# A change to a kernel

A Trainium2 kernel in raw Bass. Each change is traced through the code before it is run; then its result is given, and at the end why.

## The inputs

From the reference program:

~~~python
kernel_name = 'mk_seq_postln_d1_jaxref_r4_20a0b9'
_drawn_inputs = setup_inputs
def setup_inputs(seed: int=0):
    np.random.seed(seed)
    _w = jnp.asarray
    def _L0_attn_setup():
        import jax, jax.numpy as jnp
        import numpy as np
        HIDDEN = 512
        KEY = 512
        EPS = 1e-05
        key = jax.random.key(seed)
        k1, k2, k3 = jax.random.split(key, 3)
        B, S = (4, 512)
        x = jax.random.normal(k1, (B, S, HIDDEN), dtype=jnp.float32)
        bq = 1.0 / np.sqrt(HIDDEN)
        qkv = jax.random.uniform(k2, (HIDDEN, KEY * 3), minval=-bq, maxval=bq, dtype=jnp.float32)
        bo = 1.0 / np.sqrt(KEY)
        o_proj = jax.random.uniform(k3, (KEY, HIDDEN), minval=-bo, maxval=bo, dtype=jnp.float32)
        gamma = jnp.ones((HIDDEN,), dtype=jnp.float32)
        beta = jnp.zeros((HIDDEN,), dtype=jnp.float32)
        return {'x': x, 'qkv': qkv, 'o_proj': o_proj, 'gamma': gamma, 'beta': beta}
    _L0_attn_in = _L0_attn_setup()
    def _L0_ffn_setup():
        import jax, jax.numpy as jnp
        import numpy as np
        TOP_K = 2
        key = jax.random.key(seed)
        ks = jax.random.split(key, 5)
        B, S, D, INTER, E = (4, 512, 512, 512, 8)
        x = jax.random.normal(ks[0], (B, S, D), dtype=jnp.float32)
        w1 = jax.random.normal(ks[1], (INTER, D), dtype=jnp.float32) * (1.0 / np.sqrt(D))
        w3 = jax.random.normal(ks[2], (INTER, INTER), dtype=jnp.float32) * (1.0 / np.sqrt(INTER))
        w2 = jax.random.normal(ks[3], (D, INTER), dtype=jnp.float32) * (1.0 / np.sqrt(INTER))
        wr = jax.random.normal(ks[4], (E, D), dtype=jnp.float32) * (1.0 / np.sqrt(D))
        return {'x': x, 'w1': w1, 'w3': w3, 'w2': w2, 'wr': wr}
    _L0_ffn_in = _L0_ffn_setup()
    _d = {'L0_attn_x': _L0_attn_in['x'], 'L0_attn_qkv': _L0_attn_in['qkv'], 'L0_attn_o_proj': _L0_attn_in['o_proj'], 'L0_attn_gamma': _L0_attn_in['gamma'], 'L0_attn_beta': _L0_attn_in['beta'], 'L0_ffn_w1': _L0_ffn_in['w1'], 'L0_ffn_w3': _L0_ffn_in['w3'], 'L0_ffn_w2': _L0_ffn_in['w2'], 'L0_ffn_wr': _L0_ffn_in['wr']}
    _x0 = _d['L0_attn_x']
    _d['L0_attn_x'] = jax.random.normal(jax.random.fold_in(jax.random.key(seed), 1), (4, 2048, 512), dtype=_x0.dtype)
    del _x0
    return _d
def setup_inputs(seed=0):
    import zlib
    import numpy as np
    out = dict(_drawn_inputs(seed))
    spreads = {'L0_attn_gamma': (1.0, 0.6), 'L0_attn_beta': (0.0, 0.504)}
    factors = {'L0_attn_qkv': 3.067, 'L0_attn_o_proj': 2.912, 'L0_ffn_w1': 8.0, 'L0_ffn_wr': 8.0}
    for name, (base, spread) in spreads.items():
        noise = np.random.default_rng([zlib.crc32(name.encode()), seed]).standard_normal(out[name].shape)
        drawn = base * np.exp(spread * noise) if base else spread * noise
        out[name] = jnp.asarray(drawn.astype(out[name].dtype))
    for name, factor in factors.items():
        out[name] = (out[name] * factor).astype(out[name].dtype)
    return out
~~~

## The kernel

This version passes the check below. Parts that the changes do not touch are left out, as marked.

~~~python
from contextlib import ExitStack
import concourse.bass as bass
from concourse import mybir
from concourse.alu_op_type import AluOpType as ALU
F32 = mybir.dt.float32
F32R = mybir.dt.float32r
BF16 = mybir.dt.bfloat16
U32 = mybir.dt.uint32
ACT = mybir.ActivationFunctionType
AX = mybir.AxisListType
P = 128
D = 512
DC = D // P
EPS = 1e-5
MASKED = -3.0e38
E = 8
TOP_K = 2
DMA = 16
def attention_mlp(nc, x, wq_t, wk_t, wv_t, wo, gamma, beta, w1_t, w3_t, w2_t, wr_t, out):
    B, S = 4, x.shape[0] // 4
    TILES = S // P
    GROUP = 4
    GROUPS = TILES // GROUP
    SCALE = float(D) ** -0.5
    def chunks(t):
        return t // GROUP + 1
    def key_start(t, c):
        return GROUP * P * c - (P if c == chunks(t) - 1 and t % GROUP == 0 and t else 0)
    def width(t, c):
        return (key_start(t, c + 1) if c + 1 < chunks(t) else (t + 1) * P) - key_start(t, c)
    SLOTS = 4
    USES = TILES // SLOTS
    ROW_SCALARS = 6 * 8
    BEFORE = [sum(chunks(u) for u in range(t)) for t in range(TILES + 1)]
    CHUNKS = BEFORE[TILES]
    x1_scratch = nc.dram_tensor("x1_scratch", [B * S, D], F32, kind="Internal").ap()
    xn_scratch = nc.dram_tensor("xn_scratch", [B * S, D], F32, kind="Internal").ap()
    with ExitStack() as whole:
        def sb(name, shape, dt=F32, ctx=whole):
            return ctx.enter_context(nc.sbuf_tensor(name, shape, dt))
        def sem(name):
            return whole.enter_context(nc.semaphore(name))
        psum = whole.enter_context(nc.psum_tensor("psum", [P, 8, 512], F32))
# ... lines 44 to 93 left out
        ATTN = 6
        XBANK = 7
# ... lines 96 to 99 left out
        PARTS = (slice(0, 1), slice(1, DC))
# ... lines 101 to 137 left out
        x_rstd = sem("x_rstd")
        x_shift = sem("x_shift")
        variance_ready = sem("variance_ready")
        rstd_ready = sem("rstd_ready")
        shift_ready = sem("shift_ready")
        own = sem("own")
        PAIRS = TILES // 2
        FIRST_PAIRS = 5
        EARLY = (2, 3, 4)
        PEELED = 2
        WARMING = 14
        XUNITS = 4
        def turn_bank(n):
            return TURN0 + n % 2
        TURNS = []
        for t in range(TILES):
            if t < GROUP:
                TURNS.append(("v", t))
            if t % GROUP == GROUP - 1 and t + 1 < TILES:
                TURNS += [("v", t + 1 + j) for j in range(GROUP)]
            TURNS += [("p", t, c) for c in range(chunks(t))]
        def turn_use(t, c):
            return TURNS.index(("p", t, c))
        def v_use(tile):
            return TURNS.index(("v", tile))
        NG = B * S // (GROUP * P)
# ... lines 164 to 209 left out
        LOGIT = 4
        LOGIT_T = 5
        ACC = 7
        FINAL = 6
# ... lines 214 to 253 left out
        def fold_bank(n):
            return n if n < 7 else 3
        def h2_bank(n):
            return (n + 2) % 4
        def split_product(pe, bank, ws, w_lo, ms, m_lo_, first, last, n=512):
            o = psum[:, bank, 0:n]
            pe.matmul(o, ws, ms, start=first, stop=False, skip_group_check=True)
            pe.matmul(o, w_lo, ms, start=False, stop=False, skip_group_check=True)
            return pe.matmul(o, ws, m_lo_, start=False, stop=last, skip_group_check=True)
        QUADRANTS, LANES = 4, 32
        LOADS = QUADRANTS * DMA
        def load_x1(engine, slot, first_row):
            rows_of = x1_scratch[bass.ds(first_row, GROUP * P), :].rearrange("(t j) (c q i) -> q j c t i", j=LANES, q=QUADRANTS, i=LANES)
            for q in range(QUADRANTS):
                engine.dma_start(x1_in[q * LANES:(q + 1) * LANES, slot].rearrange("j c (t i) -> j c t i", i=LANES),
                                 rows_of[q]).then_inc(x1_loaded[slot], DMA)
        def x_pair(n, first):
            if first and n in EARLY:
                return xt_a[:, n - 1, 2 * GROUP * P:4 * GROUP * P].rearrange("p (s d) -> p s d", s=2)
            return xin[:]
        def pair_rows(dram, b, pair):
            return dram[bass.ds(b * S + 2 * pair * P, 2 * P), :].rearrange("(s p) d -> p s d", p=P)
        def stored(b, pair):
            return (b * PAIRS + pair - 1) * DMA
        def second_half(g):
            return 2 * (g + 2) + 1
        def first_half(g):
            return 2 * (g + 3)
        def ahead(b, pair, last):
            if pair < PAIRS:
                return b, pair
            return None if last else (b + 1, pair - PAIRS)
        def columns(g):
            return slice(GROUP * g * P, GROUP * (g + 1) * P)
# ... lines 288 to 291 left out
        def _(sp):
# ... lines 293 to 305 left out
            def store_x1(b, t):
                sp.wait_ge(x1_ready, b * TILES + t + 1)
                sp.dma_start(x1_scratch[bass.ds(b * S + t * P, P), :], tok[:, t % SLOTS, :]).then_inc(x1_stored[t % SLOTS], DMA)
            def store_out(b, t):
                sp.wait_ge(out_ready, 1 + b * TILES + t + 1)
                sp.dma_start(out[bass.ds(b * S + t * P, P), :], tok[:, t % SLOTS, :]).then_inc(out_stored[t % SLOTS], DMA)
            def store_xn(b, pair, first=False):
                sp.wait_ge(x_normed, b * PAIRS + pair + 1)
                sp.dma_start(pair_rows(xn_scratch, b, pair), x_pair(pair, first)).then_inc(xn_stored, DMA)
            def load_x(b, pair):
                sp.dma_start(xin[:], pair_rows(x, b, pair)).then_inc(x_loaded, DMA)
            def load_xq(b, g):
                rows_of = xn_scratch[bass.ds(b * S + g * (GROUP * P), GROUP * P), :].rearrange("(t j) (c q i) -> q j c t i", j=LANES, q=QUADRANTS, i=LANES)
                for c in range(DC):
                    for q in range(QUADRANTS):
                        sp.dma_start(xt_b[q * LANES:(q + 1) * LANES, c, columns(g)].rearrange("j (t i) -> j t i", i=LANES),
                                     rows_of[q][:, c]).then_inc(xq_loaded[g % 2], DMA)
            def tile(b, t, last=False, before=True):
                g, k = t // GROUP, t % GROUP
                slot = t % SLOTS
                sp.wait_ge(out_stored[slot], 1 + (b * USES + t // SLOTS) * DMA)
                sp.dma_start(tok[:, slot, :], x[bass.ds(b * S + t * P, P), :]).then_inc(res_loaded[slot], DMA)
                if t == TILES - 1 and not last:
                    sp.wait_ge(scores_ready, b * CHUNKS + BEFORE[t] + 1)
                    load_xq(b + 1, 0)
                normed = None
                if k == 0 and (g or before):
                    normed = ahead(b, first_half(g - 1), last) if g else (b, first_half(-1))
                if k == GROUP - 1:
                    normed = ahead(b, second_half(g), last)
                if normed:
                    store_xn(*normed)
                if t >= 2:
                    store_x1(b, t - 2)
                elif before:
                    store_x1(b - 1, TILES + t - 2)
                if t >= 3:
                    store_out(b, t - 3)
                elif before:
                    store_out(b - 1, TILES + t - 3)
                if normed:
                    sp.wait_ge(xn_stored, stored(*normed))
                    to_load = ahead(b, first_half(g) if k else second_half(g), last)
                    if to_load:
                        load_x(*to_load)
                if k == GROUP - 1:
                    if g + 2 < GROUPS:
                        sp.wait_ge(scores_ready, b * CHUNKS + 1)
                        load_xq(b, g + 2)
                    elif g + 2 > GROUPS and not last:
                        sp.wait_ge(scores_ready, b * CHUNKS + BEFORE[t] + 2)
                        load_xq(b + 1, g + 2 - GROUPS)
# ... lines 358 to 397 left out
        def _(pool):
# ... lines 399 to 411 left out
            def scale_and_shift(a, z, rooted, roots_before, done):
                o = slice(0, z - a)
                pool.tensor_tensor(var_eps[:, a:z], meanvar[:, a:z, 1], eps[:, o], ALU.add).then_inc(rooted, 1)
                pool.tensor_tensor(minus_mean[:, a:z], meanvar[:, a:z, 0], minus_one[:, o], ALU.mult).then_inc(rooted, 1)
                pool.wait_ge(rooted, roots_before + 2)
                pool.tensor_tensor(rstd[:, a:z], var_eps[:, a:z], minus_half[:, o], ALU.pow).then_inc(rooted, 1)
                pool.wait_ge(rooted, roots_before + 3)
                pool.tensor_tensor(shift[:, a:z], minus_mean[:, a:z], rstd[:, a:z], ALU.mult).then_inc(done, 1)
            def norm_x(b, pair):
                n = b * PAIRS + pair
                pool.wait_ge(x_variance, n + 1)
                scale_and_shift(2, 4, x_rstd, n * 3, x_shift)
            def norm_behind(b, t, a=0, z=2):
                n = b * TILES + t
                pool.wait_ge(variance_ready, n + 1)
                if z == 2:
                    pool.wait_ge(out_ready, 1 + n - 1)
                scale_and_shift(a, z, rstd_ready, n * 3, shift_ready)
            def tile(b, t, last=False, before=True):
                g, k = t // GROUP, t % GROUP
                pool.wait_ge(res_loaded[t % SLOTS], (b * USES + t // SLOTS + 1) * DMA)
                y = tok[:, t % SLOTS, :]
                pool.tensor_tensor(y, y, y, ALU.add).then_inc(res_doubled, 1)
                if k == GROUP - 1 and ahead(b, first_half(g), last):
                    norm_x(*ahead(b, first_half(g), last))
                if t:
                    norm_behind(b, t - 1, z=2 if before or t > 1 else 1)
                elif before:
                    norm_behind(b - 1, TILES - 1)
                if t == 0 and not before:
                    norm_x(b, EARLY[2])
                if k == 1 and ahead(b, second_half(g), last):
                    norm_x(*ahead(b, second_half(g), last))
            def batch(b, last):
                for t in range(PEELED, TILES):
                    tile(b, t, last)
                if not last:
                    for t in range(PEELED):
                        tile(b + 1, t)
            for pair in range(FIRST_PAIRS - 1):
                norm_x(0, pair)
            for t in range(PEELED):
                tile(0, t, before=False)
            with pool.Fori(0, B - 1) as b:
                batch(b, False)
# ... lines 457 to 473 left out
            def exp(i):
                pool.wait_ge(logits_shifted, i + 1)
                pool.tensor_tensor(expo[:], euler[:], shifted[:], ALU.pow).then_inc(exp_ready, 1)
# ... lines 477 to 483 left out
        def _(act):
            def weights_to_hi(pair, chunks_=range(DC)):
                for c in chunks_:
                    for i in (2 * pair, 2 * pair + 1):
                        act.wait_ge(weights_loaded[i][min(c, 1)], DMA)
                        act.activation(raw_hi[i][:, c, :], raw[i][:, c, :], ACT.Copy).then_inc(weights_hi, 1)
            def fold_to_hi(pair):
                for n in range(pair * DC, (pair + 1) * DC):
                    act.wait_ge(fold_done, n + 1)
                    act.activation((m_hi, wvo_hi)[pair][:, n % DC, :], psum[:, fold_bank(n), :], ACT.Copy).then_inc(fold_hi, 1)
            def load_x(pair):
                act.dma_start(xin[:], pair_rows(x, 0, pair)).then_inc(x_loaded, DMA)
            def turn_x(u, then_load=None):
                act.wait_ge(x_turned, u + 1)
                at = slice(2 * (u // 2) * P, 2 * (u // 2 + 1) * P)
                for k in range(2):
                    c = 2 * (u % 2) + k
                    last = act.activation(xt_b[:, c, at], psum[:, XBANK, 256 * k:256 * (k + 1)],
                                          ACT.Identity, bias=beta_sb[:, c:c + 1], scale=gamma_sb[:, c:c + 1])
                last.then_inc(affine_ready, 1)
                if then_load:
                    load_x(then_load)
            def affine_x(b, g, c):
                act.wait_ge(xq_turned, (b * GROUPS + g - 1) * DC + c + 1)
                act.activation(xt_b[:, c, columns(g)], xt_a[:, c, columns(g)],
                               ACT.Identity, bias=beta_sb[:, c:c + 1], scale=gamma_sb[:, c:c + 1]).then_inc(affine_ready, 1)
            def project_g(b, g):
                for j in range(DC):
                    act.wait_ge(g_projected, b * (GROUPS * DC) + g * DC + j + 1)
                    act.activation(g_hi[:, j, :], psum[:, j, :], ACT.Copy).then_inc(g_hi_ready, 1)
            def normalise(slot, o, y):
                return act.activation(o, y, ACT.Identity, bias=shift[:, slot:slot + 1], scale=rstd[:, slot:slot + 1])
            def norm_x(b, pair, first=False):
                act.wait_ge(x_shift, b * PAIRS + pair + 1)
                y = x_pair(pair, first)
                normalise(2, y[:, 0, :], y[:, 0, :])
                normalise(3, y[:, 1, :], y[:, 1, :]).then_inc(x_normed, 1)
            def norm_behind(b, t, slots=(0, 1)):
                act.wait_ge(shift_ready, 1 + b * TILES + t + 1)
                if 0 in slots:
                    y = tok[:, t % SLOTS, :]
                    normalise(0, y, y).then_inc(x1_ready, 1)
                if 1 in slots:
                    slot = (t - 1) % SLOTS
                    act.wait_ge(x1_stored[slot], (b * USES + (t - 1) // SLOTS + 1) * DMA)
                    y = tok[:, slot, :]
                    normalise(1, y, y).then_inc(out_ready, 1)
            def project_v(b, tile):
                act.wait_ge(v_projected, b * TILES + tile + 1)
                act.activation(v_hi[:, tile, :], psum[:, turn_bank(v_use(tile)), :], ACT.Copy).then_inc(v_hi_ready, 1)
            def exp(b, t, c):
                if c == 0:
                    act.wait_ge(bias_ready, b * TILES + t + 1)
                w, at = width(t, c), key_start(t, c)
                if t:
                    overlap = [u for u in range(chunks(t - 1)) if key_start(t - 1, u) < at + w]
                    act.wait_ge(probs_turned, 1 + b * CHUNKS + BEFORE[t - 1] + overlap[-1] + 1)
                act.activation(probs[:, at:at + w], psum[:, c, 0:w], ACT.Exp, bias=bias[:, t % 2:t % 2 + 1],
                               scale=SCALE, accum_out=sums4[:, t % 2, c:c + 1]).then_inc(probs_ready, 1)
            def exp_first(b):
                act.wait_ge(bias_ready, (b + 1) * TILES + 1)
                act.wait_ge(probs_turned, 1 + b * CHUNKS + BEFORE[TILES - 1] + 1)
                w = width(0, 0)
                act.activation(probs[:, 0:w], psum[:, 0, 0:w], ACT.Exp, bias=bias[:, 0:1],
                               scale=SCALE, accum_out=sums4[:, 0, 0:1]).then_inc(probs_ready, 1)
            def turn_probs(b, t, c):
                n = BEFORE[t] + c
                act.wait_ge(probs_turned, 1 + b * CHUNKS + n + 1)
                act.wait_ge(pv_done, 1 + b * CHUNKS + max(n - 1, 0))
                w = width(t, c)
                act.activation(pt_hi[:, n % 2, 0:w], psum[:, turn_bank(turn_use(t, c)), 0:w], ACT.Copy).then_inc(pt_hi_ready, 1)
            def load_w13(j):
                for n in (j, j + 1):
                    w = (w1_t, w3_t)[n // DC]
                    act.dma_start(xin[:, n % 2, :], w[n % DC * P:(n % DC + 1) * P, :]).then_inc(w13_loaded[n % 2], DMA)
            def split_w13(j):
                for n in (j, j + 1):
                    act.wait_ge(w13_loaded[n % 2], (n // 2 + 1) * DMA)
                    act.activation((w1_hi, w3_hi)[n // DC][:, n % DC, :], xin[:, n % 2, :], ACT.Copy).then_inc(w13_hi, 1)
            def tile(b, t, last=False, before=True):
                g, k = t // GROUP, t % GROUP
                more = g + 1 < GROUPS
                n_next = chunks(t + 1) if t + 1 < TILES else 0
                turn_probs(b, t, 0)
                if chunks(t) > 1:
                    turn_probs(b, t, 1)
                if t == 1 and not before:
                    norm_x(b, EARLY[2], first=True)
                if k == 2 and ahead(b, second_half(g), last):
                    norm_x(*ahead(b, second_half(g), last))
                if more and k == 2:
                    affine_x(b, g + 1, 2)
                    affine_x(b, g + 1, 3)
                if t == TILES - 1 and not last:
                    affine_x(b + 1, 0, 2)
                    affine_x(b + 1, 0, 3)
                for c in range(max(chunks(t), n_next)):
                    if c >= 2 and c < chunks(t):
                        turn_probs(b, t, c)
                    if c < n_next:
                        exp(b, t + 1, c)
                    if t == 0 and before:
                        norm_behind(b - 1, TILES - 2)
                    if c == 0 and t + 1 < GROUP:
                        project_v(b, t + 1)
                    if c == 2 and t == TILES - 1 and not last:
                        project_g(b + 1, 0)
                if k == GROUP - 1 and ahead(b, first_half(g), last):
                    norm_x(*ahead(b, first_half(g), last))
                if t and not (t == TILES - 1 and not last):
                    norm_behind(b, t - 1, (0, 1) if before or t > 1 else (0,))
                if more and k == 1:
                    affine_x(b, g + 1, 0)
                    affine_x(b, g + 1, 1)
                if t == TILES - 2 and not last:
                    affine_x(b + 1, 0, 0)
                    affine_x(b + 1, 0, 1)
                if more and k == 2:
                    project_v(b, GROUP * (g + 1))
                    project_g(b, g + 1)
                    for j in range(1, GROUP):
                        project_v(b, GROUP * (g + 1) + j)
                if t == TILES - 1 and not last:
                    exp_first(b)
                    project_v(b + 1, 0)
                if t == 0 and before:
                    norm_behind(b - 1, TILES - 1)
                from_tile = TILES - 1 - GROUP
                if last and from_tile <= t < TILES - 1:
                    split_w13(2 * (t - from_tile))
                if last and from_tile - 1 <= t < TILES - 2:
                    if t >= from_tile:
                        act.wait_ge(w13_split, 2 * (t - from_tile) + 2)
                    else:
                        act.wait_ge(xn_stored, stored(B - 1, PAIRS - 1))
                    load_w13(2 * (t - from_tile) + 2)
                if last and t == TILES - 2:
                    act.wait_ge(scores_ready, B * CHUNKS)
                    act.dma_start(wr_raw[:], wr_t.rearrange("(c p) n -> p c n", p=P)).then_inc(wr_loaded, DMA)
            def batch(b, last):
                for t in range(PEELED, TILES):
                    tile(b, t, last)
                if not last:
                    for t in range(PEELED):
                        tile(b + 1, t)
            load_x(0)
            weights_to_hi(0, range(1))
            norm_x(0, 0)
            weights_to_hi(0, range(1, 2))
            act.wait_ge(affine_loaded, 2 * DMA)
            turn_x(0)
            weights_to_hi(0, range(2, 3))
            turn_x(1, then_load=1)
            weights_to_hi(0, range(3, DC))
            weights_to_hi(1)
            fold_to_hi(0)
            norm_x(0, 1)
            turn_x(2)
            turn_x(3, then_load=FIRST_PAIRS)
            fold_to_hi(1)
            norm_x(0, EARLY[0], first=True)
# ... lines 645 to 653 left out
            def round_x1(i, c):
                act.wait_ge(x1_turned, i * DC + c + 1)
                act.activation(x1t_hi[:, c, :], x1t_f[:, c, :], ACT.Copy).then_inc(x1t_hi_ready, 1)
            def silu(bank, n, hi, done):
                act.activation(act_f[:, n % 2, :], psum[:, bank, :], ACT.Silu)
                act.activation(hi, psum[:, bank, :], ACT.Silu).then_inc(done, 1)
            def group(i, last):
# ... lines 661 to 670 left out
                for n in range(GROUP):
# ... lines 672 to 675 left out
                    if n < 2:
                        act.wait_ge(h1_ready, i * 4 + 3 + n)
                    else:
                        act.wait_ge(h2_ready, 1 + i * 4 + n - 1)
                        act.wait_ge(gated, i * 4 + n)
# ... lines 681 to 694 left out
        def _(dve):
            def carry_wait():
                dve.memset(unused[:], 0.0)
            def weights_to_lo(pair, chunks_=range(DC)):
                for c in chunks_:
                    for k in range(2):
                        i = 2 * pair + k
                        dve.wait_ge(weights_hi, pair * 2 * DC + 2 * c + k + 1)
                        dve.tensor_tensor(raw_lo[i][:, c, :], raw[i][:, c, :], raw_hi[i][:, c, :], ALU.subtract).then_inc(weights_split, 1)
            def fold_to_lo(pair, blocks=range(DC)):
                hi, lo = ((m_hi, m_lo), (wvo_hi, wvo_lo))[pair]
                for n in [pair * DC + block for block in blocks]:
                    dve.wait_ge(fold_hi, n + 1)
                    dve.tensor_tensor(lo[:, n % DC, :], psum[:, fold_bank(n), :], hi[:, n % DC, :], ALU.subtract).then_inc(fold_split, 1)
            FIRST_OWN = FIRST_PAIRS + 1 + 8
            OWN = PAIRS + TILES + TILES * 3 + (TILES - GROUP)
            count, last_own = [0], [0]
            at_batch = [0]
            def mine(instruction):
                instruction.then_inc(own, 1)
                count[0] += 1
                dve.wait_ge(own, at_batch[0] * OWN + count[0])
            def statistics(rows_of, a, z, requested):
                for s in range(a, z):
                    done = dve.bn_stats(stats[:, s, :], rows_of(s))
                mine(done)
                carry_wait()
                for s in range(a, z):
                    done = dve.bn_aggr(meanvar[:, s, :], stats[:, s, :])
                done.then_inc(requested, 1)
            def norm_x(b, pair, first=False):
                if first and pair in EARLY:
                    dve.wait_ge(x_early_loaded[pair - EARLY[0]], DMA)
                else:
                    dve.wait_ge(x_loaded, (pair + 1) * DMA if first else (b * PAIRS + pair - 2) * DMA)
                if not first or pair:
                    dve.wait_ge(x_normed, b * PAIRS + pair)
                y = x_pair(pair, first)
                statistics(lambda s: y[:, s - 2, :], 2, 4, x_variance)
            def split_first_x(u):
                at = slice(2 * (u // 2) * P, 2 * (u // 2 + 1) * P)
                c = slice(2 * (u % 2), 2 * (u % 2) + 2)
                dve.wait_ge(affine_ready, 1 + u + 1)
                dve.tensor_copy(xt_hi[:, c, at], xt_b[:, c, at]).then_inc(xt_hi_ready, 1)
                dve.wait_ge(xt_hi_ready, u + 1)
                dve.tensor_tensor(xt_lo[:, c, at], xt_b[:, c, at], xt_hi[:, c, at], ALU.subtract).then_inc(xt_ready, 1)
            def turn_x(b, g, c):
                dve.wait_ge(xq_loaded[g % 2], (2 * b + (g + 1) // 2) * DC * LOADS)
                dve.transpose(xt_a[:, c, columns(g)], xt_b[:, c, columns(g)]).then_inc(xq_turned, 1)
            def split_x(b, g, c):
                n = (b * GROUPS + g) * XUNITS + c + 1
                dve.wait_ge(affine_ready, 1 + n)
                dve.tensor_copy(xt_hi[:, c, columns(g)], xt_b[:, c, columns(g)]).then_inc(xt_hi_ready, 1)
                dve.wait_ge(xt_hi_ready, n)
                dve.tensor_tensor(xt_lo[:, c, columns(g)], xt_b[:, c, columns(g)], xt_hi[:, c, columns(g)],
                                  ALU.subtract).then_inc(xt_ready, 1)
            def split_g(b, g):
                for j in range(DC):
                    dve.wait_ge(g_hi_ready, b * (GROUPS * DC) + g * DC + j + 1)
                    dve.tensor_tensor(g_lo[:, j, :], psum[:, j, :], g_hi[:, j, :], ALU.subtract).then_inc(g_ready, 1)
            def split_v(b, tile):
                dve.wait_ge(v_hi_ready, b * TILES + tile + 1)
                dve.tensor_tensor(v_lo[:, tile, :], psum[:, turn_bank(v_use(tile)), :], v_hi[:, tile, :],
                                  ALU.subtract).then_inc(v_ready, 1)
            def split_probs(b, t, c):
                n, w = BEFORE[t] + c, width(t, c)
                dve.wait_ge(pt_hi_ready, b * CHUNKS + n + 1)
                dve.tensor_tensor(pt_lo[:, n % 2, 0:w], psum[:, turn_bank(turn_use(t, c)), 0:w],
                                  pt_hi[:, n % 2, 0:w], ALU.subtract).then_inc(pt_ready, 1)
            def chunk_max(b, t, c):
                dve.wait_ge(scores_ready, b * CHUNKS + BEFORE[t] + c + 1)
                return dve.tensor_reduce((rowmax if chunks(t) == 1 else rowmax4)[:, c:c + 1], psum[:, c, 0:width(t, c)], AX.X, ALU.max)
            def row_bias(b, t):
                mine(chunk_max(b, t, chunks(t) - 1))
                if chunks(t) > 1:
                    mine(dve.tensor_reduce(rowmax[:], rowmax4[:, 0:chunks(t)], AX.X, ALU.max))
                dve.tensor_scalar(bias[:, t % 2:t % 2 + 1], rowmax[:], -SCALE, None, ALU.mult).then_inc(bias_ready, 1)
            def row_sum(b, t):
                dve.wait_ge(probs_ready, 1 + b * CHUNKS + BEFORE[t + 1])
                mine(dve.tensor_reduce(rowsum[:], sums4[:, t % 2, 0:chunks(t)], AX.X, ALU.add))
                mine(dve.reciprocal(rinv[:, t % 2:t % 2 + 1], rowsum[:]))
            def residual(b, t):
                dve.wait_ge(pv_done, 1 + b * CHUNKS + BEFORE[t + 1])
                dve.wait_ge(res_doubled, b * TILES + t + 1)
                y = tok[:, t % SLOTS, :]
                dve.scalar_tensor_tensor(out=y, in0=psum[:, ATTN, :], scalar=rinv[:, t % 2:t % 2 + 1], in1=y,
                                         op0=ALU.mult, op1=ALU.add).then_inc(attn_read, 1)
            def norm_behind(b, t, a=0, z=2):
                if z == 2:
                    dve.wait_ge(shift_ready, 1 + b * TILES + t)
                    dve.wait_ge(x1_ready, b * TILES + t)
                if a == 0:
                    dve.wait_ge(attn_read, 1 + b * TILES + t + 1)
                statistics(lambda s: tok[:, (t - s) % SLOTS, :], a, z, variance_ready)
            def split_w13(j):
                for n in (j, j + 1):
                    dve.wait_ge(w13_hi, n + 1)
                    dve.tensor_tensor((w1_lo, w3_lo)[n // DC][:, n % DC, :], xin[:, n % 2, :], (w1_hi, w3_hi)[n // DC][:, n % DC, :],
                                      ALU.subtract).then_inc(w13_split, 1)
            def tile(b, t, last=False, before=True):
                g, k = t // GROUP, t % GROUP
                more = g + 1 < GROUPS
                if t:
                    residual(b, t - 1)
                if t + 1 < TILES:
                    for c in range(chunks(t + 1) - 1):
                        chunk_max(b, t + 1, c)
                split_probs(b, t, 0)
                if t + 1 < TILES:
                    row_bias(b, t + 1)
                row_sum(b, t)
                if chunks(t) > 1:
                    split_probs(b, t, 1)
                if more and k == 1:
                    for c in range(DC):
                        turn_x(b, g + 1, c)
                if more and k == 2:
                    split_x(b, g + 1, 0)
                    split_x(b, g + 1, 1)
                if t == TILES - 1 and not last:
                    split_x(b + 1, 0, 2)
                if k == GROUP - 1 and ahead(b, first_half(g), last):
                    norm_x(*ahead(b, first_half(g), last))
                if t:
                    norm_behind(b, t - 1, z=2 if before or t > 1 else 1)
                elif before:
                    norm_behind(b - 1, TILES - 1)
                if t + 1 < GROUP:
                    split_v(b, t + 1)
                if t == TILES - 1 and not last:
                    split_x(b + 1, 0, 3)
                if t == TILES - 1 and last:
                    dve.wait_ge(x1_loaded[0], LOADS)
                    turn_x1(0, 0)
                    turn_x1(0, 1)
                if chunks(t) > 2:
                    split_probs(b, t, 2)
                if t == TILES - 1 and last:
                    turn_x1(0, 2)
                    turn_x1(0, 3)
                if t == TILES - 1 and not last:
                    split_g(b + 1, 0)
                if chunks(t) > 3:
                    split_probs(b, t, 3)
                if t == TILES - 1 and last:
                    split_wr()
                if t == TILES - 2 and not last:
                    for c in range(DC):
                        turn_x(b + 1, 0, c)
                    split_x(b + 1, 0, 0)
                    split_x(b + 1, 0, 1)
                if more and k == 2:
                    split_x(b, g + 1, 2)
                    split_x(b, g + 1, 3)
                    split_v(b, GROUP * (g + 1))
                    split_g(b, g + 1)
                    for j in range(1, GROUP):
                        split_v(b, GROUP * (g + 1) + j)
                if t == 0 and not before:
                    norm_x(b, EARLY[2], first=True)
                if k == 1 and ahead(b, second_half(g), last):
                    norm_x(*ahead(b, second_half(g), last))
                from_tile = TILES - 1 - GROUP
                if last and from_tile <= t < TILES - 1:
                    split_w13(2 * (t - from_tile))
            def batch(b, last):
                at_batch[0] = b
                count[0] = FIRST_OWN
                for t in range(PEELED, TILES):
                    tile(b, t, last)
                if last:
                    split_first_x1()
                    residual(b, TILES - 1)
                    norm_behind(b, TILES - 1)
                    last_own[0] = count[0]
                else:
                    row_bias(b + 1, 0)
                    residual(b, TILES - 1)
                    split_v(b + 1, 0)
                    for t in range(PEELED):
                        tile(b + 1, t)
                    assert count[0] == FIRST_OWN + OWN
            def split_wr():
                dve.wait_ge(zeros_ready, 4)
                dve.wait_ge(wr_loaded, DMA)
                dve.tensor_copy(wr_s[:, :, 0:E], wr_raw[:]).then_inc(wr_hi, 1)
                dve.wait_ge(wr_hi, 1)
                dve.tensor_tensor(wr_s[:, :, E:2 * E], wr_raw[:], wr_s[:, :, 0:E], ALU.subtract).then_inc(wr_split, 1)
            def turn_x1(slot, c):
                dve.transpose(x1t_f[:, c, :], x1_in[:, slot, c, :]).then_inc(x1_turned, 1)
            def split_first_x1():
                for c in range(DC):
                    dve.wait_ge(x1t_hi_ready, c + 1)
                    dve.tensor_tensor(x1t_lo[:, c, :], x1t_f[:, c, :], x1t_hi[:, c, :], ALU.subtract).then_inc(x1t_ready, 1)
            norm_x(0, 0, first=True)
            weights_to_lo(0, range(2))
            split_first_x(0)
# ... lines 892 to 894 left out
            weights_to_lo(1, range(1))
            norm_x(0, 1, first=True)
            fold_to_lo(0, range(2))
            weights_to_lo(1, range(1, 2))
            fold_to_lo(0, range(2, DC))
            weights_to_lo(1, range(2, DC))
            split_first_x(2)
            norm_x(0, EARLY[0], first=True)
            split_first_x(3)
            fold_to_lo(1)
            norm_x(0, EARLY[1], first=True)
            split_g(0, 0)
            row_bias(0, 0)
            split_v(0, 0)
            for t in range(PEELED):
                tile(0, t, before=False)
            assert count[0] == FIRST_OWN
            with dve.Fori(0, B - 1) as b:
                batch(b, False)
            batch(B - 1, True)
            dve.wait_ge(iota_ready, 1)
            ROUTE = 15
            def group(i, last, parity, loads):
                count = [0]
                def mine(instruction):
                    instruction.then_inc(rown, 1)
                    count[0] += 1
                    dve.wait_ge(rown, i * ROUTE + count[0])
                def spread(a):
                    return a.unsqueeze(2).to_broadcast([P, GROUP, E])
                def split_x1(c):
                    dve.wait_ge(x1t_hi_ready, (i + 1) * DC + c + 1)
                    dve.tensor_tensor(x1t_lo[:, c, :], x1t_f[:, c, :], x1t_hi[:, c, :], ALU.subtract).then_inc(x1t_ready, 1)
                def split_h2(n):
                    dve.wait_ge(h2_hi_ready, 1 + i * 4 + n + 1)
                    dve.tensor_tensor(h2_lo[:, n % 2, :], act_f[:, n % 2, :], h2_hi[:, n % 2, :], ALU.subtract).then_inc(h2_ready, 1)
                def split_h1(n):
                    dve.wait_ge(h1_hi_ready, 1 + i * 4 + n + 1)
                    dve.tensor_tensor(h1_lo[:, n, :], act_f[:, n % 2, :], h1_hi[:, n, :], ALU.subtract).then_inc(h1_ready, 1)
# ... lines 934 to 1007 left out
        def _(pe):
            def fold_weights(pair, c, blocks):
                a, w = 2 * pair, 2 * pair + 1
                pe.wait_ge(weights_split, pair * 2 * DC + 2 * c + 2)
                for n in blocks:
# ... lines 1013 to 1017 left out
                    if c == DC - 1:
                        last.then_inc(fold_done, 1)
            def turn_x(u):
                if u % 2 == 0:
                    pe.wait_ge(x_normed, u // 2 + 1)
                pe.wait_ge(affine_ready, 1 + u)
                for k in range(2):
                    c = 2 * (u % 2) + k
                    for tile in range(2):
                        at = 256 * k + P * tile
                        last = pe.transpose(psum[:, XBANK, at:at + P], xin[:, tile, c * P:(c + 1) * P], ident[:])
                last.then_inc(x_turned, 1)
            def project_g(b, g, first=False):
                pe.wait_ge(probs_ready, 1 + b * CHUNKS + BEFORE[GROUP * g])
                at = slice(GROUP * g * P, GROUP * (g + 1) * P)
                for half in range(2):
                    pe.wait_ge(xt_ready, 1 + b * (GROUPS * XUNITS) + g * XUNITS + (3 + half if first else 2 + 2 * half))
                    for j in range(DC):
                        if first and half == 0 and j in (0, DC - 1):
                            pe.wait_ge(fold_split, (1 if j == 0 else 2) * DC)
                        cols = slice(j * P, (j + 1) * P)
                        for c in (2 * half, 2 * half + 1):
                            last = split_product(pe, j, m_hi[:, c, cols], m_lo[:, c, cols],
                                                 xt_hi[:, c, at], xt_lo[:, c, at], c == 0, c == DC - 1)
                        if half == 1:
                            last.then_inc(g_projected, 1)
            def project_v(b, tile):
                n = v_use(tile)
                free_turn_bank(b, n)
                if tile % GROUP == 0 and tile:
                    pe.wait_ge(xt_ready, 1 + (b * GROUPS + tile // GROUP + 1) * XUNITS)
                at = slice(tile * P, (tile + 1) * P)
                for c in range(DC):
                    last = split_product(pe, turn_bank(n), xt_hi[:, c, at], xt_lo[:, c, at],
                                         wvo_hi[:, c, :], wvo_lo[:, c, :], c == 0, c == DC - 1)
                last.then_inc(v_projected, 1)
            def free_turn_bank(b, n):
                if n < 2:
                    pe.wait_ge(pt_ready, 1 + b * CHUNKS)
                elif TURNS[n - 2][0] == "v":
                    pe.wait_ge(v_ready, b * TILES + TURNS[n - 2][1] + 1)
                else:
                    _, t, c = TURNS[n - 2]
                    pe.wait_ge(pt_ready, 1 + b * CHUNKS + BEFORE[t] + c + 1)
            def score(b, t, c):
                pe.wait_ge(probs_ready, 1 + b * CHUNKS + (min(BEFORE[t - 1] + c + 1, BEFORE[t]) if t else 0))
                w = width(t, c)
                q = slice(t % GROUP * P, (t % GROUP + 1) * P)
                keys = slice(key_start(t, c), key_start(t, c) + w)
                for k in range(DC):
                    if c == 0 and t % GROUP == 0:
                        pe.wait_ge(g_ready, b * (GROUPS * DC) + (t // GROUP) * DC + k + 1)
                    last = split_product(pe, c, g_hi[:, k, q], g_lo[:, k, q], xt_hi[:, k, keys], xt_lo[:, k, keys],
                                         k == 0, k == DC - 1, w)
                    if k == 0 and c == chunks(t) - 1:
                        pe.matmul(psum[:, c, w - P:w], ident_bf[:], mask_bf[:], start=False, stop=False, skip_group_check=True)
                last.then_inc(scores_ready, 1)
            def turn_probs(b, t, c):
                n = turn_use(t, c)
                pe.wait_ge(probs_ready, 1 + b * CHUNKS + BEFORE[t] + c + 1)
                free_turn_bank(b, n)
                for k in range(width(t, c) // P):
                    last = pe.transpose(psum[:, turn_bank(n), k * P:(k + 1) * P],
                                        probs[:, key_start(t, c) + k * P:key_start(t, c) + (k + 1) * P], ident[:])
                last.then_inc(probs_turned, 1)
            def attend(b, t, c):
                n = BEFORE[t] + c
                if c == 0:
                    pe.wait_ge(attn_read, 1 + b * TILES + t)
                    if t < GROUP or t % GROUP == 0:
                        pe.wait_ge(v_ready, b * TILES + (t + 1 if t < GROUP else t + GROUP))
                pe.wait_ge(pt_ready, 1 + b * CHUNKS + n + 1)
                blocks = width(t, c) // P
                for k in range(blocks):
                    at = slice(k * P, (k + 1) * P)
                    key = key_start(t, c) // P + k
                    last = split_product(pe, ATTN, pt_hi[:, n % 2, at], pt_lo[:, n % 2, at], v_hi[:, key, :], v_lo[:, key, :],
                                         key == 0, c == chunks(t) - 1 and k == blocks - 1)
                last.then_inc(pv_done, 1)
            def tile(b, t, last=False, before=True):
                g, k = t // GROUP, t % GROUP
                more = g + 1 < GROUPS
                if t + 1 < TILES:
                    for c in range(chunks(t + 1) - 1):
                        score(b, t + 1, c)
                turn_probs(b, t, 0)
                if t + 1 < TILES:
                    score(b, t + 1, chunks(t + 1) - 1)
                if t + 1 < GROUP:
                    project_v(b, t + 1)
                for c in range(chunks(t)):
                    if c + 1 < chunks(t):
                        turn_probs(b, t, c + 1)
                    attend(b, t, c)
                    if c == 1 and t == TILES - 1 and not last:
                        project_g(b + 1, 0)
                    if c == 2 and t == TILES - 1 and not last:
                        score(b + 1, 0, 0)
                if more and k == 2:
                    project_v(b, GROUP * (g + 1))
                    project_g(b, g + 1)
                    for j in range(1, GROUP):
                        project_v(b, GROUP * (g + 1) + j)
            def batch(b, last):
                for t in range(PEELED, TILES):
                    tile(b, t, last)
                if not last:
                    project_v(b + 1, 0)
                    for t in range(PEELED):
                        tile(b + 1, t)
            pe.wait_ge(consts_ready, 3)
            for _ in range(WARMING):
                pe.matmul(psum[:, XBANK, 0:P], ident[:], ident[:], start=True, stop=True)
            fold_weights(0, 0, (0, 1))
            turn_x(0)
            fold_weights(0, 0, (2, 3))
            turn_x(1)
            for c in range(1, DC):
                fold_weights(0, c, range(DC))
            for c in range(2):
                fold_weights(1, c, range(DC - 1))
            turn_x(2)
            for c in range(2, DC):
                fold_weights(1, c, range(DC - 1))
            turn_x(3)
            for c in range(DC):
                fold_weights(1, c, (DC - 1,))
# ... lines 1145 to 1151 left out
            batch(B - 1, True)
            def gate(i, n, before=False):
                if n == 0:
                    pe.wait_ge(gates_ready, 2 * i + 2)
                pe.wait_ge(h2_ready, 1 + i * 4 + (0 if before else n + 1))
                pe.matmul(psum[:, ACC, :], gates_s[:, n, :], h2_hi[:, n % 2, :], start=False, stop=False, skip_group_check=True)
                pe.matmul(psum[:, ACC, :], gates_s[:, n, :], h2_lo[:, n % 2, :], start=False, stop=False, skip_group_check=True).then_inc(gated, 1)
# ... lines 1159 to 1212 left out
def kernel(L0_attn_x, L0_attn_qkv, L0_attn_o_proj, L0_attn_gamma, L0_attn_beta, L0_ffn_w1, L0_ffn_w3, L0_ffn_w2, L0_ffn_wr):
# ... lines 1214 to 1233 left out
    args = [nc.dram_tensor(k, a.shape, mybir.dt.from_np(a.dtype), kind="ExternalInput").ap() for k, a in arrays.items()]
    out = nc.dram_tensor("out_dram", arrays["in_x"].shape, F32, kind="ExternalOutput").ap()
# ... lines 1236 to 1239 left out
~~~

## The check

Each version is built for the chip and then run in the instruction-level simulator with its race detector on. The run must end, and the outputs must be finite and agree with the reference within bounds. A version can fail by a data race, a semaphore race, a deadlock, NaN or inf, wrong values, a read of memory that it has not written, or a refusal by the build. The simulator fills memory that was never written with NaN and refuses most reads of bytes that still belong to an earlier tile.

## Change 1, to the kernel above

~~~diff
--- before.py
+++ after.py
@@ -144,7 +144,7 @@
         PAIRS = TILES // 2
         FIRST_PAIRS = 5
         EARLY = (2, 3, 4)
-        PEELED = 2
+        PEELED = 2 * GROUP
         WARMING = 14
         XUNITS = 4
         def turn_bank(n):
@@ -440,7 +440,7 @@
                     norm_behind(b - 1, TILES - 1)
                 if t == 0 and not before:
                     norm_x(b, EARLY[2])
-                if k == 1 and ahead(b, second_half(g), last):
+                if k == 2 and ahead(b, second_half(g), last):
                     norm_x(*ahead(b, second_half(g), last))
             def batch(b, last):
                 for t in range(PEELED, TILES):
@@ -564,16 +564,12 @@
                 g, k = t // GROUP, t % GROUP
                 more = g + 1 < GROUPS
                 n_next = chunks(t + 1) if t + 1 < TILES else 0
-                turn_probs(b, t, 0)
+                if t != TILES - 1:
+                    turn_probs(b, t, 0)
                 if chunks(t) > 1:
                     turn_probs(b, t, 1)
                 if t == 1 and not before:
                     norm_x(b, EARLY[2], first=True)
-                if k == 2 and ahead(b, second_half(g), last):
-                    norm_x(*ahead(b, second_half(g), last))
-                if more and k == 2:
-                    affine_x(b, g + 1, 2)
-                    affine_x(b, g + 1, 3)
                 if t == TILES - 1 and not last:
                     affine_x(b + 1, 0, 2)
                     affine_x(b + 1, 0, 3)
@@ -588,18 +584,23 @@
                         project_v(b, t + 1)
                     if c == 2 and t == TILES - 1 and not last:
                         project_g(b + 1, 0)
+                if t == TILES - 2:
+                    turn_probs(b, TILES - 1, 0)
                 if k == GROUP - 1 and ahead(b, first_half(g), last):
                     norm_x(*ahead(b, first_half(g), last))
                 if t and not (t == TILES - 1 and not last):
                     norm_behind(b, t - 1, (0, 1) if before or t > 1 else (0,))
-                if more and k == 1:
-                    affine_x(b, g + 1, 0)
-                    affine_x(b, g + 1, 1)
+                if more and (k == 0 and g or t == 1 and not before):
+                    for c in range(DC):
+                        affine_x(b, g + 1, c)
                 if t == TILES - 2 and not last:
                     affine_x(b + 1, 0, 0)
                     affine_x(b + 1, 0, 1)
+                    norm_x(*ahead(b, second_half(g), last))
                 if more and k == 2:
                     project_v(b, GROUP * (g + 1))
+                    if ahead(b, second_half(g), last):
+                        norm_x(*ahead(b, second_half(g), last))
                     project_g(b, g + 1)
                     for j in range(1, GROUP):
                         project_v(b, GROUP * (g + 1) + j)
@@ -608,6 +609,8 @@
                     project_v(b + 1, 0)
                 if t == 0 and before:
                     norm_behind(b - 1, TILES - 1)
+                    for c in range(DC):
+                        affine_x(b, 1, c)
                 from_tile = TILES - 1 - GROUP
                 if last and from_tile <= t < TILES - 1:
                     split_w13(2 * (t - from_tile))
@@ -706,9 +709,8 @@
                 for n in [pair * DC + block for block in blocks]:
                     dve.wait_ge(fold_hi, n + 1)
                     dve.tensor_tensor(lo[:, n % DC, :], psum[:, fold_bank(n), :], hi[:, n % DC, :], ALU.subtract).then_inc(fold_split, 1)
-            FIRST_OWN = FIRST_PAIRS + 1 + 8
             OWN = PAIRS + TILES + TILES * 3 + (TILES - GROUP)
-            count, last_own = [0], [0]
+            count, first_own, last_own = [0], [0], [0]
             at_batch = [0]
             def mine(instruction):
                 instruction.then_inc(own, 1)
@@ -799,18 +801,16 @@
                 if t + 1 < TILES:
                     for c in range(chunks(t + 1) - 1):
                         chunk_max(b, t + 1, c)
-                split_probs(b, t, 0)
+                if t != TILES - 1:
+                    split_probs(b, t, 0)
                 if t + 1 < TILES:
                     row_bias(b, t + 1)
                 row_sum(b, t)
                 if chunks(t) > 1:
                     split_probs(b, t, 1)
-                if more and k == 1:
-                    for c in range(DC):
-                        turn_x(b, g + 1, c)
-                if more and k == 2:
-                    split_x(b, g + 1, 0)
-                    split_x(b, g + 1, 1)
+                if more and k == 2 and g:
+                    split_x(b, g + 1, 2)
+                    split_x(b, g + 1, 3)
                 if t == TILES - 1 and not last:
                     split_x(b + 1, 0, 2)
                 if k == GROUP - 1 and ahead(b, first_half(g), last):
@@ -836,6 +836,8 @@
                     split_g(b + 1, 0)
                 if chunks(t) > 3:
                     split_probs(b, t, 3)
+                if t == TILES - 2:
+                    split_probs(b, TILES - 1, 0)
                 if t == TILES - 1 and last:
                     split_wr()
                 if t == TILES - 2 and not last:
@@ -843,23 +845,28 @@
                         turn_x(b + 1, 0, c)
                     split_x(b + 1, 0, 0)
                     split_x(b + 1, 0, 1)
+                    norm_x(*ahead(b, second_half(g), last))
+                if more and (k == 0 and g or t == 1 and not before):
+                    for c in range(DC):
+                        turn_x(b, g + 1, c)
+                if more and k == 1:
+                    for c in range(2 if g else DC):
+                        split_x(b, g + 1, c)
                 if more and k == 2:
-                    split_x(b, g + 1, 2)
-                    split_x(b, g + 1, 3)
                     split_v(b, GROUP * (g + 1))
+                    if ahead(b, second_half(g), last):
+                        norm_x(*ahead(b, second_half(g), last))
                     split_g(b, g + 1)
                     for j in range(1, GROUP):
                         split_v(b, GROUP * (g + 1) + j)
                 if t == 0 and not before:
                     norm_x(b, EARLY[2], first=True)
-                if k == 1 and ahead(b, second_half(g), last):
-                    norm_x(*ahead(b, second_half(g), last))
                 from_tile = TILES - 1 - GROUP
                 if last and from_tile <= t < TILES - 1:
                     split_w13(2 * (t - from_tile))
             def batch(b, last):
                 at_batch[0] = b
-                count[0] = FIRST_OWN
+                count[0] = first_own[0]
                 for t in range(PEELED, TILES):
                     tile(b, t, last)
                 if last:
@@ -870,10 +877,12 @@
                 else:
                     row_bias(b + 1, 0)
                     residual(b, TILES - 1)
+                    for c in range(DC):
+                        turn_x(b + 1, 1, c)
                     split_v(b + 1, 0)
                     for t in range(PEELED):
                         tile(b + 1, t)
-                    assert count[0] == FIRST_OWN + OWN
+                    assert count[0] == first_own[0] + OWN
             def split_wr():
                 dve.wait_ge(zeros_ready, 4)
                 dve.wait_ge(wr_loaded, DMA)
@@ -908,7 +917,7 @@
             split_v(0, 0)
             for t in range(PEELED):
                 tile(0, t, before=False)
-            assert count[0] == FIRST_OWN
+            first_own[0] = count[0]
             with dve.Fori(0, B - 1) as b:
                 batch(b, False)
             batch(B - 1, True)
@@ -1100,7 +1109,8 @@
                 if t + 1 < TILES:
                     for c in range(chunks(t + 1) - 1):
                         score(b, t + 1, c)
-                turn_probs(b, t, 0)
+                if t != TILES - 1:
+                    turn_probs(b, t, 0)
                 if t + 1 < TILES:
                     score(b, t + 1, chunks(t + 1) - 1)
                 if t + 1 < GROUP:
@@ -1108,6 +1118,8 @@
                 for c in range(chunks(t)):
                     if c + 1 < chunks(t):
                         turn_probs(b, t, c + 1)
+                    elif t == TILES - 2:
+                        turn_probs(b, TILES - 1, 0)
                     attend(b, t, c)
                     if c == 1 and t == TILES - 1 and not last:
                         project_g(b + 1, 0)
~~~

### Trace

1. Hunks in order.
- `PEELED` 2 → 8: loop split on pool, ACT, DVE, PE; SP's loop lines are left out.
- Pool: `norm_x(second_half)` from k==1 to k==2.
- ACT: `turn_probs(15,0)` moves into tile 14 (turn bank, `pt_hi`, `pt_hi_ready`); `norm_x(second_half)` moves behind `project_v` at k==2, or into the t==14 block; `affine_x` moves to t=1 (first batch), t=4, t=8, or t=0 for later batches (`xt_a`, `xt_b`, `affine_ready`).
- DVE: `FIRST_OWN` is replaced by the measured `first_own`; `split_probs(15,0)` moves into tile 14; `turn_x`, `split_x` and `norm_x` move (`xq_turned`, `xt_hi`, `xt_lo`, `own`); `turn_x(b+1,1,c)` goes to the batch end.
- PE: `turn_probs(15,0)` goes before `attend(14,3)`.

2. Constants. S=2048, TILES=16, GROUPS=4, PAIRS=8. chunks(t) runs 1,1,1,1,2,…,4, so CHUNKS=40. The Fori body now does tiles 8..15 of b, then 0..7 of b+1. In peeled tiles 2..7 `before=False` changes nothing by the printed tests: each is `t > 1`, `t == 0`, `t == 1`, `g or before`, or an `elif before` with small t. In SP, t==2 skips `store_out(b - 1, ...)` rightly for batch 0. SP's and ACT's peeled loops are left out, so their exact ranges stay unseen.

3. Does `own` still count right? `OWN` = 8+16+48+12 = 84. One body has pair norms at t=10, 11, 14, 15 and 2, 3, 6, 7: 8. `norm_behind` comes once per tile: 16. `row_bias` covers tiles 9..15, 0, 1..8: 16, of which 12 have chunks > 1. `row_sum` gives 32. The total is 84, and batch b starts at b*84 + `first_own[0]`, set after the peeled tiles and before Fori is traced. The assert `count[0] == first_own[0] + OWN` holds.

4. Pair order. `second_half(g)` = 5, 7, 9, 11 and `first_half(g)` = 6, 8, 10, 12. DVE, pool and ACT now all run second at k==2 after `norm_behind` and first at k==3 before it. For g=3, DVE and ACT use the t==14 block under `not last`, and pool uses `ahead(...)`, which is None when last. The sequence 4, 5, 6, … is the same on three engines, so counts on `x_variance`, `x_shift` and `x_normed` match.

5. Can the later `norm_x` block? At t=2, pair 5 needs `x_loaded` 48 in batch 0: loads of pairs 0, 1 and `FIRST_PAIRS`. It also needs `x_normed` 5, whose last comes from ACT at t=1. In later batches SP loads it at k==0. ACT waits in `norm_x` between `project_v(4)` and `project_g`; DVE does `split_v(4)`, then `norm_x`, then `split_g`, so its norm never waits for ACT's `project_g`. Pool reaches it after `norm_behind(1)`, whose variance DVE gave earlier in tile 2. SP stores pair 5 at t=3. This closes without a cycle.

6. `turn_x` and `affine_x` coverage. First batch: group 1 is turned at t=1, affine at t=1, and split in all four units at t=1 (`2 if g else DC`). Group 2: turn t=4, affine t=4, split 0,1 at t=5 and 2,3 at t=6. Group 3: t=8, 8, 9, 10. Group 0 of b+1: turn t=14, affine 14/15, split 14/15. Group 1 of b+1: turned at DVE's batch end, affine at ACT t=0, split at t=1. Every unit occurs once, in increasing order, so `1 + n` on `affine_ready`, `n` on `xt_hi_ready` and `(b * GROUPS + g - 1) * DC + c + 1` on `xq_turned` hit the right instruction.

7. Is the data loaded by then? SP loads group 2 at t=3 after `xn_stored` ≥ `stored(0,5)` = 64, i.e. stores of pairs 2..5. DVE's turn at t=4 waits `xq_loaded[0]` ≥ 1*DC*LOADS. Group 3: SP t=7, turn t=8, value 2. Group 1 of b+1: SP at t=15 stores pair 3 (normed on ACT at t=14), then loads; the turn waits value 3 for b+1=1. The Trainium skill's DMA page says only the full count means all data landed; each wait asks for the full multiple.

8. Does the earlier turn of group 2 overwrite early pairs? `x_pair` keeps pairs 2..4 in `xt_a` rows 1..3, columns 1024..2047, which are groups 2 and 3. The turn at t=4 follows the load that was issued behind `xn_stored` 64, so those stores have finished reading.

9. Overwriting `xt_hi`, `xt_lo` columns(1) for b+1 while PE scores b? The chain is split ← `affine_ready` ← `xq_turned` ← `xq_loaded[1]` ← SP's `scores_ready` at BEFORE[15]+2, i.e. after score(15,1), whose keys are 512..1023. That orders the last reader. Group 0 has BEFORE[15]+1, and groups 2, 3 wait for a score of the new batch.

10. Tile 14 with the early turn. PE: scores 15,0..2; turn(14,0); score(15,3); turn/attend alternating; then turn(15,0), attend(14,3). Turn(15,0) waits for exp(15,0), which needs `row_bias(15)`, done on DVE before its row sum. `free_turn_bank` asks `pt_ready` for (14,2), two uses back in `TURNS`, since no v entry precedes t=15. DVE splits (14,2), (14,3), (15,0) in that order; ACT turns them in the same order. Nothing needs tile 15.

11. `pt_hi` slot: n=BEFORE[15]=36, slot 0, last read by attend 34=(14,2). ACT waits `pv_done` ≥ 1+b*40+35, which covers chunk 34; PE issues attend(14,2) before turn(15,0). `pt_lo` follows through `pt_hi_ready`. At t=15 all three engines skip (15,0), and `attend(15,0)` finds `pt_ready` given. PE's c==3 branch is the `elif`, so the turn occurs once.

12. Does tile 14 deadlock through group 0? DVE `turn_x(b+1,0)` needs SP tile 15's first load, which waits for `out_stored` of tile 11 (from ACT tile 13) and score(15,0). SP's `store_xn` of (b+1,3) comes after that load. ACT then does affine 0,1 and the norm; DVE splits 0,1, then gives the statistics. No loop back.

13. Batch end and t=0. DVE's `turn_x(b+1,1)` waits on SP tile 15, which needs `x1_ready` for 13 and `out_ready` for 12 from ACT's tile 14, then `xn_stored` and scores. None depends on DVE after residual(15). ACT's `affine_x(b,1,c)` at t=0 sits after `norm_behind(b-1,15)`, whose DVE half runs in tile 0; DVE then finds affine at t=1. PE's `project_v(4)` at t=2 asks all four group-1 units.

14. Same-engine neighbours on DVE: at t=15 `row_sum` now follows `residual(14)` directly. The residual reads `rinv[:,0]`, while row 15 writes index 1, and each result passes `mine`. The new `turn_x` and `split_x` neighbours touch different groups or wait through ACT. No new operand shape appears.

15. Forecast. No count or order breaks in the printed lines. The riskiest access is the early `turn_probs(15,0)` on the turn bank and `pt_hi` slot 0, closed by `free_turn_bank` and `pv_done`. What remains open is the left-out loop code on SP and ACT and any hidden use of `FIRST_OWN`. A pass is expected.

Verdict before the run: it passes the check (chance of passing: 84 in 100).

### Result

The version deadlocked.

~~~text
DeadlockException: Deadlock detected!
simulate(): machine quiescent with 11 timeline(s) still parked — deadlock:
  The program has branches, so an instruction said to be still to come may never run.
  Core 0: DVE is stuck at I-4583 (EventSemaphore, just before kernel.py:721): x_loaded (Sem117) is 464 and must be >= 480. Everything found on this core that adds to it has run; ACT I-1833 (DMACopy, kernel.py:495) is the last in program order.
  Core 0: PL is stuck at I-1611 (TensorTensor, kernel.py:414): x_variance (Sem159) is 32 and must be >= 33. DVE I-3699 (BNStatsAggregate, kernel.py:725) adds 1 on each pass of its loop, and DVE is stuck in that loop at I-4583; 7 more instructions would add to it.
  Core 0: ACT is stuck at I-2654 (Activation, kernel.py:515): x_shift (Sem161) is 32 and must be >= 33. PL I-1279 (TensorTensor, kernel.py:419) adds 1 on each pass of its loop, and PL is stuck in that loop at I-1611; 7 more instructions would add to it.
  Core 0: PE i
~~~

## Trying a fix

DVE lacks one x load: 464 is 29 loads, all 32 pairs less the three of `EARLY`. The 480 it needs is `(b * PAIRS + pair - 2) * DMA` with `b * PAIRS + pair` = 32, a pair of batch 4, which does not exist. Pool asks 33 of `x_variance` and ACT 33 of `x_shift` for the same pair; PE's line is cut. With `PEELED = 2 * GROUP` the loop's last pass runs `tile(3, 7)` without `last`. There `first_half(1)` = 8, so `ahead` gives (4, 0) instead of None. Tile 7 of a batch must therefore run in `batch`'s first half, where the final batch passes `last`. Tiles 0..6 ask at most pair 7. Ending the peel one tile earlier mends all three engines through one constant; guarding each norm would need a test on the loop's run-time `b`.

~~~diff
--- before.py
+++ after.py
@@ -145,5 +145,5 @@
         FIRST_PAIRS = 5
         EARLY = (2, 3, 4)
-        PEELED = 2 * GROUP
+        PEELED = 2 * GROUP - 1
         WARMING = 14
         XUNITS = 4
~~~

Tile 7 of batch 3 now gets `last=True`, so no engine asks for pair 32. One loop pass still covers sixteen tiles and eight pair norms: `OWN` stays 84, and `first_own` is measured after tile 6. The left-out loops on SP and ACT likely use the constant consistently or not at all. The remaining risk is the final batch's tail with the early `turn_probs` of tile 15, which the deadlock kept from running; its printed waits look closed. Chance of passing: 87 in 100.

The patched version passed the check.

The pass confirms that pair (4, 0) was the only missing load and that the last batch's tail, which DVE, Pool and ACT did not reach in the deadlocked run, ends correctly; the patched version was not run on a chip. The patch cures the fault and gives up one peeled tile. "must therefore" is too strong: a `Fori` ending one pass earlier, with batch 2 traced apart, could also pass `last`. The forecast's reading of the left-out loops remains a guess; PE's loop over the first batches is left out too.

## Why change 1 failed

The rule comes from the code: a peeled tile is traced once for all trips as `tile(b + 1, t)`, with `last=False`, so it must not look past its own batch.

With `PEELED = 2` this held: tiles 0 and 1 look no further than `second_half(0)` = 5, and tile 7 of the final batch ran under `batch(B - 1, True)`.

A chip would hang too, since the Trainium skill's debugging page lists unsatisfiable semaphore waits as a cause of hangs.

The trace in hindsight. Step 15 is where it went wrong; steps 2, 3 and 4 are true as far as they bear on this fault, but leave the requested pair unchecked. Step 2 tested only `before` in the peeled tiles and never `last`, though the call is `tile(b + 1, t)` under `if not last:`.

Step 3 listed norms at "2, 3, 6, 7" and its 84 is right for `own`. That count is the same on every trip, so it cannot show that the pair exists.

Step 4 listed `first_half(g)` = 8 for g=1 and matched the three engines' order. They do agree, but on the third trip they agree on a pair that has no load. The last Fori trip, b=2, was not worked through with numbers, so step 15's "No count or order breaks in the printed lines" is false.

The order in which step 10 places `turn_probs(15, 0)` also stands in the patched version.

To carry over. When a change moves more tiles of the next batch into a loop body built with `last=False`, run the final trip with real numbers and check that every look-ahead in those tiles still names a batch that exists.
